# A change to a kernel

A Trainium2 kernel in Tile for eight cores. Each change is traced through the code before it is run; then its result is given, and at the end why.

## The inputs

From the reference program:

~~~python
kernel_name = 'mk_hybrid_d1_jaxref_r4_96247f'
~~~

The reference program's inputs, by name, type and shape, before any split over the cores:

~~~text
L0_attn_a_x: bfloat16 [16, 512, 256]
L0_attn_a_ln_gamma: bfloat16 [256]
L0_attn_a_ln_beta: bfloat16 [256]
L0_attn_a_Wq: bfloat16 [256, 256]
L0_attn_a_bq: bfloat16 [256]
L0_attn_a_Wk: bfloat16 [256, 256]
L0_attn_a_bk: bfloat16 [256]
L0_attn_a_Wv: bfloat16 [256, 256]
L0_attn_a_bv: bfloat16 [256]
L0_attn_a_Wo: bfloat16 [256, 256]
L0_attn_a_bo: bfloat16 [256]
L0_attn_b_Wq: bfloat16 [256, 256]
L0_attn_b_bq: bfloat16 [256]
L0_attn_b_Wk: bfloat16 [256, 256]
L0_attn_b_bk: bfloat16 [256]
L0_attn_b_Wv: bfloat16 [256, 256]
L0_attn_b_bv: bfloat16 [256]
L0_attn_b_Wo: bfloat16 [256, 256]
L0_attn_b_bo: bfloat16 [256]
L0_attn_b_pos_bias: bfloat16 [16, 1023]
L0_ffn_w_gate: bfloat16 [704, 256]
L0_ffn_w_up: bfloat16 [704, 256]
L0_ffn_w_down: bfloat16 [256, 704]
~~~

## The kernel

This version passes the check below. Parts that the changes do not touch are left out, as marked.

~~~python
import numpy as np
import ml_dtypes
import concourse.bass as bass
import concourse.tile as tile
from concourse import mybir
F32 = mybir.dt.float32
BF = mybir.dt.bfloat16
FP16 = mybir.dt.float16
U16 = mybir.dt.uint16
AF = mybir.ActivationFunctionType
ALU = mybir.AluOpType
AX = mybir.AxisListType
PSUM = bass.MemoryType.PSUM
D = 256
L = 512
# ... lines 16 to 18 left out
EPS = 1e-5
NEG = -1.0e9
PFX_A = "L0_attn_a_"
PFX_B = "L0_attn_b_"
# ... lines 23 to 26 left out
def _bf(a):
    return np.asarray(a, np.float32).astype(ml_dtypes.bfloat16)
def _consts():
    c = {}
    c["ident"] = _bf(np.eye(128))
    j64 = np.zeros((128, 64))
    for p in range(128):
        j64[p, 63 - p % 64] = 1.0
    c["j64"] = _bf(j64)
    neg = np.zeros((128, 2, 128))
    i64 = np.zeros((128, 64))
    for p in range(128):
        i64[p, p % 64] = 1.0
        for cc in range(2):
            neg[p, cc, : 64 * cc + p % 64] = NEG
    c["negm"] = _bf(neg.reshape(128, 256))
    c["i64"] = _bf(i64)
    dsel = np.zeros((128, 2, 4, 32))
    sel = np.zeros((128, 4, 2, 128))
    for q in range(4):
        for r in range(4):
            for cc in range(2):
                dsel[32 * r + 16, cc, q, cc * 16 + 4 * q + r] = 1.0
                sel[cc * 16 + 4 * q + r, q, cc, 32 * r : 32 * r + 16] = 1.0
    c["dsel"] = _bf(dsel.reshape(128, 256))
    c["sel"] = _bf(sel.reshape(128, 8 * 128))
    blk = np.zeros((128, 128))
    for p in range(128):
# ... lines 55 to 61 stand in the diff
    rope = np.concatenate([np.cos(fr).T[m], np.sin(fr).T[m]], axis=1).astype(np.float32)
# ... lines 63 to 87 stand in the diff
    nc = k.nc
# ... lines 89 to 175 stand in the diff
                nc.gpsimd.tensor_copy(
                    tp[:, o, :].rearrange("p (h e) -> p h e", e=32)[:, :, 0:16], t[:, o, :].rearrange("p (h e) -> p h e", e=16)
# ... lines 178 to 184 stand in the diff
            nk = 2
        pad = n in ("Wq", "Wk")
# ... lines 187 to 196 stand in the diff
                    wt[:, kk, :].rearrange("p (h e) -> p h e", e=32)[:, :, 0:16], ps[:, kk, :].rearrange("p (h e) -> p h e", e=16)
                )
# ... lines 199 to 229 stand in the diff
    v = nc.vector
    ab = sp.tile([P, C, N], BF, name="qab" + nm)
    v.tensor_scalar(ab[:].bitcast(U16), src[:].bitcast(U16), 0x7FFF, None, ALU.bitwise_and)
    sc = sp.tile([P, C, nb], F32, name="qsc" + nm)
    v.tensor_reduce(sc[:], ab[:].rearrange("p c (b t) -> p c b t", t=16), AX.X, ALU.max)
    v.tensor_scalar(sc[:], sc[:], 1.0 / 6.0, 1e-12, ALU.mult, ALU.max)
    rs = sp.tile([P, C, nb], F32, name="qrs" + nm)
    v.reciprocal(rs[:], sc[:])
    v.tensor_scalar(rs[:], rs[:], 2.0**-14, None, ALU.mult)
    v.tensor_scalar(sc[:], sc[:], 2.0**14, None, ALU.mult)
    xs = sp.tile([P, C, N], FP16, name="qxs" + nm)
    out = sp.tile([P, C, N], BF, name="qout" + nm)
    for c in range(C):
        v.tensor_tensor(
            xs[:, c, :].rearrange("p (b t) -> p b t", t=16),
            src[:, c, :].rearrange("p (b t) -> p b t", t=16),
            rs[:, c, :].unsqueeze(2).to_broadcast([P, nb, 16]),
            ALU.mult,
        )
    q = ab[:].bitcast(U16)
    v.tensor_scalar(q, xs[:].bitcast(U16), -0.25, 1.0 / 512.0, ALU.add, ALU.mult)
    v.tensor_scalar(xs[:].bitcast(U16), q, 512.0, None, ALU.mult)
    for c in range(C):
        v.tensor_tensor(
            out[:, c, :].rearrange("p (t b) -> p b t", t=16),
            xs[:, c, :].rearrange("p (b t) -> p b t", t=16),
            sc[:, c, :].unsqueeze(2).to_broadcast([P, nb, 16]),
            ALU.mult,
        )
    return out
def load_ffn(k, ins):
    nc, sp = k.nc, k.prep
    pid = nc.sync.partition_id()
    k.rawgu = sp.tile([88, 2, D], BF, name="raw_gu")
    for w, n in enumerate(("gate", "up")):
        src = ins["L0_ffn_w_" + n][:, :].rearrange("(b c tt) f -> c tt b f", c=8, tt=2)
        for tt in range(2):
            nc.sync.dma_start(out=k.rawgu[tt * 44 : (tt + 1) * 44, w, :], in_=src[bass.ds(pid, 1), tt])
    k.rawd = sp.tile([32, 1, FF], BF, name="raw_d")
    src = ins["L0_ffn_w_down"][:, :].rearrange("(b c tt) f -> c tt b f", c=8, tt=2)
    for tt in range(2):
        nc.sync.dma_start(out=k.rawd[tt * 16 : (tt + 1) * 16, 0, :], in_=src[bass.ds(pid, 1), tt])
def prep_ffn(k):
    nc, cp, sp = k.nc, k.const, k.prep
# ... lines 274 to 282 stand in the diff
            o = w * 176 + kk * 88
            nc.tensor.transpose(ps[:, o : o + 88], qgu[:, w, kk * 128 : (kk + 1) * 128], k.ident[0:88, 0:88])
    for c in range(6):
        n = 128 if c < 5 else 64
# ... lines 287 to 296 stand in the diff
        inc = cc.remote_dma_broadcast_einops(k.wall[:], mine[:], remote_sem=recv, repeat="R p f -> S p R f")
        cc.wait_inc(recv, inc, acquire=[k.wall[:]])
def w_gu(k, w, kk, n0):
    o = w * 176 + kk * 88
    return k.wall[:, n0 // 88 : n0 // 88 + 4, o : o + 88]
def w_down(k, c, n):
    return k.wall[0:n, :, 352 + 32 * c : 384 + 32 * c]
# ... lines 304 to 316 stand in the diff
def transpose_in(k, src, xt, n0, eng):
    nc = k.nc
    n = src.shape[1]
# ... lines 320 to 326 stand in the diff
    else:
        nc.vector.tensor_copy(dst, ps[:])
def proj(k, xt, w, ch, name):
    nc = k.nc
    ps = mm_tile(k, [128, L], F32, name)
    for kk in range(2):
        nc.tensor.matmul(ps[:], lhsT=w[:, kk, ch * 128 : (ch + 1) * 128], rhs=xt[:, kk, :], start=kk == 0, stop=kk == 1)
    return ps
def proj_v(k, xt, wv, bv, vp):
    nc = k.nc
    for j in range(0, 4, 2):
        ps = mm_tile(k, [128, 2, D], F32, "pv")
        for jj in range(2):
            for kk in range(2):
                nc.tensor.matmul(
                    ps[:, jj, :],
                    lhsT=xt[:, kk, (j + jj) * 128 : (j + jj + 1) * 128],
                    rhs=wv[:, kk, :],
                    start=kk == 0,
# ... lines 346 to 348 left out
        nc.vector.tensor_copy(
            vp[:, j : j + 2, :].rearrange("p j (h e) -> p j h e", e=32)[:, :, :, 0:16],
            ps[:].rearrange("p j (h e) -> p j h e", e=16),
        )
def qk_a(k, st):
    nc = k.nc
    xt = st.xt
    q = k.work.tile([128, 2, L], BF, name="qA", tag="q")
    kt = k.work.tile([128, 4, 2, L], BF, name="kA", tag="k")
    kv = [kt[:, p] for p in range(4)]
    for ch in range(2):
        for i, n in enumerate(("Wq", "Wk")):
            p0 = proj(k, xt, k.wA[n], ch, "p0")
            t1 = k.work.tile([128, L], F32, name="rt1", tag="rt1")
            nc.vector.scalar_tensor_tensor(t1[:], p0[:], k.bA[:, 4 * i + ch : 4 * i + ch + 1], k.cosT, ALU.add, ALU.mult)
            p1 = proj(k, xt, k.wA[n + "r"], ch, "p1")
            t2 = k.work.tile([128, L], F32, name="rt2", tag="rt2")
            nc.vector.scalar_tensor_tensor(t2[:], p1[:], k.bA[:, 4 * i + 2 + ch : 4 * i + 3 + ch], k.sinT, ALU.add, ALU.mult)
            if n == "Wq":
                nc.gpsimd.tensor_tensor(q[:, ch, :], t1[:], t2[:], ALU.add)
            else:
# ... lines 370 to 377 stand in the diff
    xt = st.xt
    q = k.work.tile([128, 4, L], BF, name="qB", tag="q")
    kt = k.work.tile([128, 2, 4, L], BF, name="kB", tag="k")
    for c in range(4):
        p0 = mm_tile(k, [128, L], F32, "p0")
        for kk in range(2):
            nc.tensor.matmul(
                p0[:], lhsT=k.wB["Wq"][:, kk, c * 128 : (c + 1) * 128], rhs=xt[:, kk, :], start=kk == 0, stop=False, skip_group_check=True
# ... lines 386 to 399 stand in the diff
    nc = k.nc
    q0 = ih * HL
    if kind == "A":
        kc, qc = st.kv[2 * quad + p][:, ch], st.q[:, ch]
    else:
        kc, qc = st.kv[p][:, 2 * ch + quad], st.q[:, 2 * ch + quad]
    for c in range(2):
        for x in range(2):
            rows = slice(64 * x, 64 * x + 64)
            nc.tensor.matmul(
                s[64 * c : 64 * c + 64, x, i0:HL],
                lhsT=kc[rows, jb * 128 + 64 * c : jb * 128 + 64 * c + 64],
                rhs=qc[rows, q0 + i0 : q0 + HL],
                start=True,
                stop=kind == "A" and jb // 2 != ih,
                tile_position=(64 * x, 64 * c),
            )
    if kind == "A" and jb // 2 != ih:
        return
    for c in range(2):
        for x in range(2):
            rows = slice(64 * x, 64 * x + 64)
# ... lines 422 to 429 left out
def attention(k, kind, st, vp, ih):
# ... lines 431 to 433 left out
    def pv(o, pt, ch, jb, i0):
        for quad in range(2):
            for r in range(4):
                h = ch * 8 + (4 * (r // 2) + 2 * quad + r % 2 if kind == "A" else 4 * quad + r)
                nc.tensor.matmul(
                    o[32 * r : 32 * r + 32, quad, i0:HL],
                    lhsT=vp[:, jb, 32 * h : 32 * h + 32],
                    rhs=pt[:, 4 * quad + r, i0:HL],
                    start=(jb == 0 and quad == 0),
                    stop=(jb == nj - 1 and quad == 1),
                    tile_position=(0, 32 * r),
                    skip_group_check=True,
                )
        if jb == nj - 1:
            nc.scalar.copy(ob[:, 2 * ch : 2 * ch + 2, :], o[:])
            if ch == 1:
                st.done[ih] = ob
    for ch in range(2):
        o = k.po.tile([128, 2, HL], F32, name="o")
        for jb in range(nj):
            i0 = max(0, jb * 128 - ih * HL) if kind == "A" else 0
            pt = k.ppool.tile([128, 8, HL], BF, name="pt")
            for quad in range(2):
                for p in range(2):
# ... lines 458 to 464 stand in the diff
                    k.pvq.append(lambda o=o, pt=pt, c=ch, j=jb, z=i0: pv(o, pt, c, j, z))
                yield
# ... lines 467 to 474 stand in the diff
    for c in range(2):
        for q in range(4):
            nc.tensor.matmul(den[:], lhsT=k.dsel[:, c, q, :], rhs=ob[:, q, c * 128 : (c + 1) * 128], start=n == 0, stop=n == 7)
            n += 1
# ... lines 479 to 484 stand in the diff
        for q in range(2):
            for c in range(2):
                nc.tensor.matmul(
# ... lines 488 to 500 stand in the diff
            nc.tensor.matmul(ps[:, i, :], lhsT=on[:, q, i * 128 : (i + 1) * 128], rhs=wo[:, q, :], start=q == 0, stop=False)
        nc.tensor.matmul(ps[:, i, :], lhsT=k.ones[0:1, 0:128], rhs=bo[:], start=False, stop=True)
# ... lines 503 to 533 stand in the diff
    st.res = k.resid.tile([128, 4, D], F32, name="resA", tag="r")
    for i in range(4):
        g.tensor_scalar(
            st.res[:, i, :].rearrange("p (t b) -> p t b", t=16),
            xin[:, i, :].rearrange("p (b t) -> p t b", t=16),
            r1[:, i : i + 1],
            nm[:, i : i + 1],
            ALU.mult,
            ALU.add,
        )
# ... lines 544 to 563 stand in the diff
    qp = k.qpool
    ab = qp.tile([128, n, width], BF, name="ab" + nm)
    nc.vector.tensor_scalar(ab[:].bitcast(U16), src[:].bitcast(U16), 0x7FFF, None, ALU.bitwise_and)
    wdt = width
    while wdt > nb:
        hf = wdt // 2
        nc.vector.tensor_tensor(ab[:, :, 0:hf], ab[:, :, 0:hf], ab[:, :, hf:wdt], ALU.max)
        wdt = hf
    sc = qp.tile([128, n, nb], F32, name="sc" + nm)
    nc.vector.tensor_scalar(sc[:], ab[:, :, 0:nb], post / 6.0, 1e-12, ALU.mult, ALU.max)
    rs = qp.tile([128, n, nb], F32, name="rs" + nm)
    nc.vector.reciprocal(rs[:], sc[:])
    rsb = qp.tile([128, n, nb], BF, name="rsb" + nm)
    nc.vector.tensor_scalar(rsb[:], rs[:], post * 2.0**-14, None, ALU.mult)
    scb = qp.tile([128, n, nb], BF, name="scb" + nm)
    nc.vector.tensor_scalar(scb[:], sc[:], 2.0**14, None, ALU.mult)
    xs = src[:].bitcast(FP16)
    def v4(t):
        return t.rearrange("p n (t b) -> p n t b", t=16)
    def bc(t):
        return t[:].unsqueeze(2).to_broadcast([128, n, 16, nb])
# ... lines 585 to 607 stand in the diff
            if tail:
                g = k.ps.tile([128, 2, L], F32, name="s")[:, 0, 0:352]
            else:
                g = mm_tile(k, [128, 352], F32, "g")[:, :]
            u = mm_tile(k, [128, 352], F32, "u")[:, :]
            for w, ps in ((0, g), (1, u)):
                for kk in range(2):
                    nc.tensor.matmul(
                        ps, lhsT=xt[:, kk, ii * 128 : (ii + 1) * 128], rhs=w_gu(k, w, kk, n0), start=kk == 0, stop=kk == 1
                    )
            if tail:
                sg = k.work.tile([128, 352], BF, name="sgt", tag="sg")
                nc.scalar.activation(sg[:], g, AF.Silu)
            else:
                th = k.work.tile([128, 352], F32, name="th", tag="th")
                nc.scalar.activation(th[:], g, AF.Tanh, scale=0.5)
# ... lines 624 to 669 stand in the diff
    k.tc, k.nc = tc, nc
    x = ins["L0_attn_a_x"]
# ... lines 672 to 678 stand in the diff
        tc.tile_pool(name="qpool", bufs=2) as k.qpool,
        tc.tile_pool(name="ps", bufs=2, space=PSUM) as k.ps,
        tc.tile_pool(name="po", bufs=1, space=PSUM) as k.po,
# ... lines 682 to 709 stand in the diff
        def epi_b(b, ih):
            if ih == 0:
                stage(b, "x3")
            yield from epilogue(k, st[b], ih, k.wB["Wo"], k.boB, st[b].x2, st[b].x3)
        def ffn1(b, ih):
            if ih == 0:
                stage(b, "x2")
# ... lines 717 to 723 stand in the diff
                    d[:].rearrange("p (t b) -> p t b", t=16),
# ... lines 725 to 745 stand in the diff
    spans = ((0, 6), (6, 8))
    every = [nc.dram_tensor(f"every{n}", [128, 8, (b - a) * D], BF) for n, (a, b) in enumerate(spans)]
    def send(cc, n, sem):
        a, b = spans[n]
        mine = obf[:, a:b, :].rearrange("p i f -> p (i f)")
        return cc.remote_dma_broadcast_einops(every[n][:, :, :], mine, remote_sem=sem, repeat="R p f -> S p R f")
    def store(n):
        a, b = spans[n]
        for r in range(8):
            eng = nc.sync if r % 2 == 0 else nc.scalar
            eng.dma_start(out=o[r, :, a:b, :], in_=every[n][:, r, :].rearrange("p (i f) -> p i f", f=D))
    with tc.collective(replica_groups=[list(range(8))], shared_outs=[e[:, :, :] for e in every], sems=2) as cc:
        s0, s1 = cc.sems
        inc0 = send(cc, 0, s0)
        last()
        cc.wait_inc(s0, inc0, acquire=[every[0][:, :, :]])
        store(0)
        inc1 = send(cc, 1, s1)
        cc.wait_inc(s1, inc1, acquire=[every[1][:, :, :]])
        store(1)
~~~

## The check

Each version is built for the chip and then run in the instruction-level simulator with its race detector on. The run must end, and the outputs must be finite and agree with the reference within bounds. A version can fail by a data race, a semaphore race, a deadlock, NaN or inf, wrong values, a read of memory that it has not written, or a refusal by the build. The simulator fills memory that was never written with NaN and refuses most reads of bytes that still belong to an earlier tile. Tile gives a tile its slot at its first write; tiles of one tag take their slots in the order in which the code first writes them, while other ready work may be reordered; a deadlock over slots is found when the kernel is built. The race detector takes semaphore waits and drains, with what follows from them, as order. Queue order serves between TensorE's matmuls and transposes, except in the row-tile case below; on another engine it does not order a compute instruction's write after an earlier compute instruction's read, whatever the distance. It also counts as data races, when nothing orders them, two engines on one PSUM bank and 32-partition quadrant, reads included; two matmuls from different row tiles of one tiling mode into one bank and quadrant; and two Pool instructions in which different Q7 cores both read or both write the same 16 partitions, the cores being counted from each operand's start partition. A wait on an engine's compute instruction covers its earlier compute instructions. Most reads of SBUF or PSUM bytes last written under another tensor's name are refused, padding included.

## Change 1, to the kernel above

~~~diff
--- before.py
+++ after.py
@@ -55,7 +55,7 @@
         if p % 32 < 16:
             blk[p, p // 32 * 32 + 16] = -STAND_BETA * 4.0
     c["blk"] = _bf(blk)
-    c["ones"] = _bf(np.ones((128, L)))
+    c["ones"] = _bf(np.ones((128, 128)))
     inv = 1.0 / 10000.0 ** (np.arange(0, 16, 2, dtype=np.float32) / 16)
     fr = np.arange(L, dtype=np.float32)[:, None] * inv[None, :].astype(np.float32)
     m = (np.arange(128) % 16) // 2
@@ -63,25 +63,38 @@
     p = np.arange(128)
     masks = [(p // 16) % 4 == e for e in range(4)] + [(p // 32) % 2 == e for e in range(2)]
     masks = np.stack(masks, axis=1).astype(np.float32)
-    c["f32c"] = np.concatenate([rope, masks, -0.5 * np.ones((128, 4), np.float32)], axis=1)
+    c["rope"] = rope
+    c["small"] = np.concatenate([masks, -0.5 * np.ones((128, 4), np.float32)], axis=1)
     return c
 class Ctx:
     pass
 def load_consts(k):
     nc, cp = k.nc, k.const
     cs = _consts()
-    for name, arr in cs.items():
-        d = nc.inline_tensor(arr, name="cst_" + name)
-        t = cp.tile(list(arr.shape), F32 if arr.dtype == np.float32 else BF, name="c_" + name)
-        nc.scalar.dma_start(out=t[:], in_=d[:, :])
-        setattr(k, name, t)
-    k.dsel = k.dsel[:].rearrange("p (c q m) -> p c q m", c=2, q=4)
-    k.sel = k.sel[:].rearrange("p (q c m) -> p q c m", q=4, c=2)
-    k.cosT = k.f32c[:, 0:L]
-    k.sinT = k.f32c[:, L : 2 * L]
-    k.mA = [k.f32c[:, 2 * L + e : 2 * L + e + 1] for e in range(4)]
-    k.mB = [k.f32c[:, 2 * L + 4 + e : 2 * L + 5 + e] for e in range(2)]
-    k.mhalf = k.f32c[:, 2 * L + 6 : 2 * L + 10]
+    first = ("ident", "ones")
+    later = ("i64", "negm", "j64", "dsel", "sel", "blk")
+    for group, names in (("c0", first), ("c1", later)):
+        arr = np.concatenate([cs[n] for n in names], axis=1)
+        d = nc.inline_tensor(arr, name="cst_" + group)
+        t = cp.tile(list(arr.shape), BF, name=group)
+        k.loads[group] = lambda t=t, d=d: nc.scalar.dma_start(out=t[:], in_=d[:, :])
+        o = 0
+        for n in names:
+            w = cs[n].shape[1]
+            setattr(k, n, t[:, o : o + w])
+            o += w
+    for n in ("rope", "small"):
+        d = nc.inline_tensor(cs[n], name="cst_" + n)
+        t = cp.tile(list(cs[n].shape), F32, name=n)
+        k.loads[n] = lambda t=t, d=d: nc.scalar.dma_start(out=t[:], in_=d[:, :])
+        setattr(k, n, t)
+    k.dsel = k.dsel.rearrange("p (c q m) -> p c q m", c=2, q=4)
+    k.sel = k.sel.rearrange("p (q c m) -> p q c m", q=4, c=2)
+    k.cosT = k.rope[:, 0:L]
+    k.sinT = k.rope[:, L : 2 * L]
+    k.mA = [k.small[:, e : e + 1] for e in range(4)]
+    k.mB = [k.small[:, 4 + e : 5 + e] for e in range(2)]
+    k.mhalf = k.small[:, 6:10]
 def mm_tile(k, shape, dt, name):
     return k.pmm.tile(shape, dt, name=name, tag="mm")
 def row_to_col(k, dst_ap, row_ap):
@@ -89,87 +102,107 @@
     n = row_ap.shape[1] // 128
     ps = mm_tile(k, [128, n], F32, "r2c")
     for i in range(n):
-        nc.tensor.matmul(ps[:, i : i + 1], lhsT=row_ap[:, i * 128 : (i + 1) * 128], rhs=k.one32[:], start=True, stop=True)
+        nc.tensor.matmul(
+            ps[:, i : i + 1], lhsT=row_ap[:, i * 128 : (i + 1) * 128], rhs=k.ones[0:1, 0:1], start=True, stop=True
+        )
     nc.vector.tensor_copy(dst_ap, ps[:, :])
 def prep_a(k, ins):
     nc, cp, sp = k.nc, k.const, k.prep
-    w = {}
-    for n in ("Wq", "Wk", "Wv"):
-        t = sp.tile([128, 2, D], BF, name="raw_" + n, tag="raw", bufs=4)
-        nc.sync.dma_start(out=t[:], in_=ins[PFX_A + n][:, :].rearrange("(k p) o -> p k o", p=128))
-        w[n] = t
-    gam = sp.tile([128, 2], BF, name="gam")
-    bet = sp.tile([128, 2], BF, name="bet")
-    rows = sp.tile([1, 4 * D], BF, name="rowsA", tag="rows")
-    nc.scalar.dma_start(out=gam[:], in_=ins[PFX_A + "ln_gamma"][:].rearrange("(k p) -> p k", p=128))
-    nc.scalar.dma_start(out=bet[:], in_=ins[PFX_A + "ln_beta"][:].rearrange("(k p) -> p k", p=128))
-    for i, n in enumerate(("bq", "bk", "bv", "bo")):
-        nc.scalar.dma_start(out=rows[:, i * D : (i + 1) * D], in_=ins[PFX_A + n][:].rearrange("(a f) -> a f", a=1))
-    gam32 = sp.tile([128, 2], F32, name="gam32")
-    nc.vector.tensor_copy(gam32[:], gam[:])
-    k.one32 = cp.tile([1, 1], F32, name="one32")
-    nc.vector.memset(k.one32[:], 1.0)
     k.wA = {}
     for n in ("Wq", "Wk", "Wv"):
-        t = cp.tile([128, 2, D], BF, name="wA_" + n)
-        for kk in range(2):
-            if n == "Wq":
-                nc.vector.tensor_scalar(t[:, kk, :], w[n][:, kk, :], gam32[:, kk : kk + 1], 0.25, ALU.mult, ALU.mult)
-            else:
-                nc.vector.tensor_scalar(t[:, kk, :], w[n][:, kk, :], gam32[:, kk : kk + 1], None, ALU.mult)
-        k.wA[n] = t
-        if n != "Wv":
-            r = cp.tile([128, 2, D], BF, name="wAr_" + n)
-            tv = t[:].rearrange("p k (m two) -> p k m two", two=2)
-            rv = r[:].rearrange("p k (m two) -> p k m two", two=2)
-            nc.scalar.mul(rv[:, :, :, 0], tv[:, :, :, 1], -1.0)
-            nc.scalar.copy(rv[:, :, :, 1], tv[:, :, :, 0])
-            k.wA[n + "r"] = r
-    brow = sp.tile([1, 4 * D], F32, name="browA", tag="brow")
+        k.wA[n] = cp.tile([128, 2, D], BF, name="wA_" + n)
+    k.brow = sp.tile([1, 8, 128], BF, name="browA", tag="browA")
     k.bvA = cp.tile([1, D], BF, name="bvA")
-    for i, n in enumerate(("Wq", "Wk", "Wv")):
-        ps = mm_tile(k, [1, D], F32, "brow")
-        for kk in range(2):
-            nc.tensor.matmul(ps[:], lhsT=bet[:, kk : kk + 1], rhs=w[n][:, kk, :], start=kk == 0, stop=kk == 1)
-        if n == "Wv":
-            nc.vector.tensor_tensor(k.bvA[:], ps[:], rows[:, 2 * D : 3 * D], ALU.add)
-        else:
-            dst = brow[:, 2 * i * D : (2 * i + 1) * D]
-            rot = brow[:, (2 * i + 1) * D : (2 * i + 2) * D].rearrange("a (m two) -> a m two", two=2)
-            nc.vector.tensor_tensor(dst, ps[:], rows[:, i * D : (i + 1) * D], ALU.add)
-            if n == "Wq":
-                nc.vector.tensor_scalar(dst, dst, 0.25, None, ALU.mult)
-            dv = dst.rearrange("a (m two) -> a m two", two=2)
-            nc.vector.tensor_scalar(rot[:, :, 0], dv[:, :, 1], -1.0, None, ALU.mult)
-            nc.vector.tensor_copy(rot[:, :, 1], dv[:, :, 0])
-    k.bA = cp.tile([128, 8], F32, name="bA")
-    row_to_col(k, k.bA[:], brow[:, :])
-    wo = sp.tile([128, 4, D], BF, name="raw_Wo", tag="wopad")
+    k.gam = cp.tile([128, D], BF, name="gam")
+    k.bet = cp.tile([128, D], BF, name="bet")
+    def ld_w(n):
+        nc.sync.dma_start(out=k.wA[n][:], in_=ins[PFX_A + n][:, :].rearrange("(k p) o -> p k o", p=128))
+    def ld_row(dst, n):
+        nc.sync.dma_start(out=dst, in_=ins[PFX_A + n][:].rearrange("(a f) -> a f", a=1))
+    def ld_bcast(dst, n):
+        src = ins[PFX_A + n][:]
+        nc.scalar.dma_start(out=dst[:], in_=bass.AP(src.tensor, src.offset, [[0, 128], [1, D]]))
+    k.loads["small"]()
+    ld_bcast(k.gam, "ln_gamma")
+    ld_bcast(k.bet, "ln_beta")
+    k.loads["c0"]()
+    k.loads["rope"]()
+    for i, n in enumerate(("q", "k")):
+        ld_w("W" + n)
+        ld_row(k.brow[:, 4 * i : 4 * i + 2, :].rearrange("a c f -> a (c f)"), "b" + n)
+    ld_w("Wv")
+    ld_row(k.bvA[:], "bv")
+    k.loads["c1"]()
+def bias_a(k):
+    nc = k.nc
+    for n in ("Wq", "Wk"):
+        t = k.wA[n]
+        r = k.const.tile([128, 2, D], BF, name="wAr_" + n)
+        tv = t[:].rearrange("p k (m two) -> p k m two", two=2)
+        rv = r[:].rearrange("p k (m two) -> p k m two", two=2)
+        nc.scalar.mul(rv[:, :, :, 0], tv[:, :, :, 1], -1.0)
+        nc.gpsimd.tensor_copy(rv[:, :, :, 1], tv[:, :, :, 0])
+        k.wA[n + "r"] = r
+    v = k.brow[:].rearrange("a (i j c) (m two) -> a i j (c m) two", i=2, j=2, two=2)
+    nc.vector.tensor_scalar(v[:, :, 1, :, 0], v[:, :, 0, :, 1], -1.0, None, ALU.mult)
+    nc.vector.tensor_copy(v[:, :, 1, :, 1], v[:, :, 0, :, 0])
+    k.bA = k.const.tile([128, 8], F32, name="bA")
+    row_to_col(k, k.bA[:], k.brow[:].rearrange("a c f -> a (c f)"))
+def load_wo(k, ins):
+    nc, cp, sp = k.nc, k.const, k.prep
+    k.rawWo = wo = sp.tile([128, 4, D], BF, name="raw_Wo", tag="wopad")
     nc.gpsimd.memset(wo[:], 0.0)
     src = ins[PFX_A + "Wo"][:, :].rearrange("(c x u p d) o -> x p d c u o", c=2, x=2, u=2, p=2)
     for r in range(4):
         for c in range(2):
             nc.sync.dma_start(out=wo[32 * r : 32 * r + 16, 2 * c : 2 * c + 2, :], in_=src[r // 2, r % 2][:, c])
+    k.rowboA = sp.tile([1, D], BF, name="rowboA")
+    nc.sync.dma_start(out=k.rowboA[:], in_=ins[PFX_A + "bo"][:].rearrange("(a f) -> a f", a=1))
+def prep_wo(k):
+    nc, cp, wo = k.nc, k.const, k.rawWo
     k.woA = cp.tile([128, 4, D], BF, name="woA")
     for q in range(4):
-        nc.scalar.copy(k.woA[:, q, :].rearrange("p (t b) -> p t b", t=16), wo[:, q, :].rearrange("p (b t) -> p t b", t=16))
-    k.boA = perm_row(k, "A", rows[:, 3 * D : 4 * D])
+        nc.gpsimd.tensor_copy(k.woA[:, q, :].rearrange("p (t b) -> p t b", t=16), wo[:, q, :].rearrange("p (b t) -> p t b", t=16))
+    k.boA = perm_row(k, "A", k.rowboA[:])
+    yield 0.0, 0.0, 2.5
 def perm_row(k, tagn, row):
     out = k.const.tile([1, D], BF, name="bo" + tagn)
     k.nc.vector.tensor_copy(out[:].rearrange("a (t b) -> a t b", t=16), row.rearrange("a (b t) -> a t b", t=16))
     return out
-def prep_b(k, ins):
+def load_b(k, ins):
     nc, cp, sp = k.nc, k.const, k.prep
-    k.wB = {}
+    k.rawB = {}
     for n in ("Wq", "Wk", "Wv", "Wo"):
-        t = sp.tile([128, 2, D], BF, name="rawB_" + n, tag="raw", bufs=4)
+        t = sp.tile([128, 2, D], BF, name="rawB_" + n)
         src = ins[PFX_B + n]
         if n == "Wo":
             for kk in range(2):
-                nc.sync.dma_start(
-                    out=t[:, kk, :],
-                    in_=src[:, :].rearrange("(b t) f -> t b f", t=16)[8 * kk : 8 * kk + 8],
-                )
+                nc.sync.dma_start(out=t[:, kk, :], in_=src[:, :].rearrange("(b t) f -> t b f", t=16)[8 * kk : 8 * kk + 8])
+        else:
+            nc.sync.dma_start(out=t[:], in_=src[:, :].rearrange("(k p) f -> p k f", p=128))
+        k.rawB[n] = t
+    k.rowsB = sp.tile([1, 3 * D], BF, name="rowsB")
+    for i, n in enumerate(("bq", "bk", "bo")):
+        nc.sync.dma_start(out=k.rowsB[:, i * D : (i + 1) * D], in_=ins[PFX_B + n][:].rearrange("(a f) -> a f", a=1))
+    k.bvB = cp.tile([1, D], BF, name="bvB")
+    nc.sync.dma_start(out=k.bvB[:], in_=ins[PFX_B + "bv"][:].rearrange("(a f) -> a f", a=1))
+    base = ins[PFX_B + "pos_bias"][:, :]
+    k.T = []
+    for c in range(8):
+        t = cp.tile([128, 960], BF, name=f"T{c}")
+        for g in range(2):
+            src = bass.AP(base.tensor, base.offset + (4 * (c // 2) + c % 2 + 2 * g) * 1023, [[1, 64], [1, 960]])
+            nc.sync.dma_start(out=t[64 * g : 64 * g + 64, :], in_=src)
+        k.T.append(t)
+def prep_b(k):
+    nc, cp, sp = k.nc, k.const, k.prep
+    k.wB = {}
+    rows = k.rowsB
+    prow = sp.tile([1, 4 * D], BF, name="prowB")
+    nc.gpsimd.memset(prow[:], 0.0)
+    for n in ("Wq", "Wk", "Wv", "Wo"):
+        t = k.rawB[n]
+        if n == "Wo":
             tp = sp.tile([128, 2, 512], BF, name="padB_" + n, tag="wopad")
             nc.gpsimd.memset(tp[:], 0.0)
             for o in range(2):
@@ -178,7 +211,6 @@
                 )
             nk = 4
         else:
-            nc.sync.dma_start(out=t[:], in_=src[:, :].rearrange("(k p) f -> p k f", p=128))
             tp = sp.tile([128, 2, D], BF, name="permB_" + n, tag="perm")
             for o in range(2):
                 nc.gpsimd.tensor_copy(tp[:, o, :].rearrange("p (t b) -> p t b", t=16), t[:, o, :].rearrange("p (b t) -> p t b", t=16))
@@ -187,10 +219,11 @@
         wt = cp.tile([128, nk, 512 if pad else D], BF, name="wB_" + n)
         if pad:
             nc.gpsimd.memset(wt[:], 0.0)
+        yield 0.0, 0.0, 4.0
         ps = mm_tile(k, [128, nk, D], BF, "wBt")
         for kk in range(nk):
             for o in range(2):
-                nc.tensor.transpose(ps[:, kk, o * 128 : (o + 1) * 128], tp[:, o, kk * 128 : (kk + 1) * 128], k.ident[:])
+                nc.tensor.transpose(ps[:, kk, o * 128 : (o + 1) * 128], tp[:, o, kk * 128 : (kk + 1) * 128], k.ident)
         if pad:
             for kk in range(2):
                 nc.vector.tensor_copy(
@@ -199,31 +232,17 @@
         else:
             nc.vector.tensor_copy(wt[:], ps[:])
         k.wB[n] = wt
-        yield
-    rows = sp.tile([1, 3 * D], BF, name="rowsB", tag="rowsB")
-    prow = sp.tile([1, 4 * D], F32, name="prowB", tag="brow")
-    nc.vector.memset(prow[:], 0.0)
-    for i, n in enumerate(("bq", "bk", "bo")):
-        nc.sync.dma_start(out=rows[:, i * D : (i + 1) * D], in_=ins[PFX_B + n][:].rearrange("(a f) -> a f", a=1))
+        yield 0.4, 0.6, 1.0
     for i, n in enumerate(("bq", "bk")):
         pv = prow[:, i * 512 : (i + 1) * 512].rearrange("a (h e) -> a h e", e=32)
         nc.vector.tensor_copy(pv[:, :, 0:16], rows[:, i * D : (i + 1) * D].rearrange("a (h e) -> a h e", e=16))
         if n == "bk":
             nc.vector.memset(pv[:, :, 16:17], 1.0)
-    k.bvB = cp.tile([1, D], BF, name="bvB")
-    nc.sync.dma_start(out=k.bvB[:], in_=ins[PFX_B + "bv"][:].rearrange("(a f) -> a f", a=1))
     k.bB = cp.tile([128, 8], F32, name="bB")
+    yield 0.0, 0.5, 1.0
     row_to_col(k, k.bB[:], prow[:, :])
     k.boB = perm_row(k, "B", rows[:, 2 * D : 3 * D])
-    yield
-    base = ins[PFX_B + "pos_bias"][:, :]
-    k.T = []
-    for c in range(8):
-        t = cp.tile([128, 960], BF, name=f"T{c}")
-        for g in range(2):
-            src = bass.AP(base.tensor, base.offset + (4 * (c // 2) + c % 2 + 2 * g) * 1023, [[1, 64], [1, 960]])
-            nc.sync.dma_start(out=t[64 * g : 64 * g + 64, :], in_=src)
-        k.T.append(t)
+    yield 0.4, 0.3, 0.0
 def quant_w(k, src, P, C, N, nm):
     nc, sp = k.nc, k.prep
     nb = N // 16
@@ -274,9 +293,9 @@
     mine = sp.tile([128, 544], BF, name="wmine")
     nc.gpsimd.memset(mine[:, 512:544], 0.0)
     qgu = quant_w(k, k.rawgu, 88, 2, D, "gu")
-    yield
+    yield 0.0, 3.5, 0.0
     qd = quant_w(k, k.rawd, 32, 1, FF, "d")
-    yield
+    yield 0.0, 3.5, 0.8
     ps = mm_tile(k, [128, 544], BF, "wt")
     for w in range(2):
         for kk in range(2):
@@ -287,10 +306,10 @@
         nc.tensor.transpose(ps[0:n, 352 + 32 * c : 384 + 32 * c], qd[:, 0, c * 128 : c * 128 + n], k.ident[0:32, 0:32])
     nc.scalar.copy(mine[:, 0:512], ps[:, 0:512])
     nc.scalar.copy(mine[0:64, 512:544], ps[0:64, 512:544])
-    yield
+    yield 0.6, 0.0, 1.0
     k.wall = cp.tile([128, 8, 544], BF, name="wall")
     share_weights(k, mine)
-    yield
+    yield 0.0, 0.0, 0.0
 def share_weights(k, mine):
     with k.tc.collective(replica_groups=[list(range(8))], shared_outs=[k.wall[:]], sems=1) as cc:
         (recv,) = cc.sems
@@ -304,13 +323,13 @@
 def ln_stats(k, tiles):
     nc = k.nc
     n = len(tiles)
-    st = k.small.tile([128, n, 6], F32, name="bnst")
-    mv = k.small.tile([128, n, 2], F32, name="bnmv")
+    st = k.sm.tile([128, n, 6], F32, name="bnst")
+    mv = k.sm.tile([128, n, 2], F32, name="bnmv")
     for i in range(n):
         nc.vector.bn_stats(st[:, i, :], tiles[i])
         nc.vector.bn_aggr(mv[:, i, :], st[:, i, :])
-    ve = k.small.tile([128, n], F32, name="bnve")
-    rstd = k.small.tile([128, n], F32, name="bnrs")
+    ve = k.sm.tile([128, n], F32, name="bnve")
+    rstd = k.sm.tile([128, n], F32, name="bnrs")
     nc.gpsimd.tensor_scalar(ve[:], mv[:, :, 1], EPS, None, ALU.add)
     nc.gpsimd.tensor_tensor(rstd[:], ve[:], k.mhalf[:, 0:n], ALU.pow)
     return mv, rstd
@@ -320,7 +339,7 @@
     ps = mm_tile(k, [128, 2, n * 128], BF, "tin")
     for i in range(n):
         for kk in range(2):
-            nc.tensor.transpose(ps[:, kk, i * 128 : (i + 1) * 128], src[:, i, kk * 128 : (kk + 1) * 128], k.ident[:])
+            nc.tensor.transpose(ps[:, kk, i * 128 : (i + 1) * 128], src[:, i, kk * 128 : (kk + 1) * 128], k.ident)
     dst = xt[:, :, n0 * 128 : (n0 + n) * 128]
     if eng == "act":
         nc.scalar.copy(dst, ps[:])
@@ -370,8 +389,8 @@
                 kr = k.work.tile([128, L], BF, name="kr", tag="kr")
                 nc.gpsimd.tensor_tensor(kr[:], t1[:], t2[:], ALU.add)
                 for p in range(4):
-                    nc.vector.tensor_scalar(kv[p][:, ch, :], kr[:], k.mA[p], None, ALU.mult)
-            yield
+                    (nc.gpsimd if p % 2 else nc.vector).tensor_scalar(kv[p][:, ch, :], kr[:], k.mA[p], None, ALU.mult)
+            yield 0.9, 1.4, 0.0
     st.q, st.kv = q, kv
 def qk_b(k, st):
     nc = k.nc
@@ -386,14 +405,15 @@
             )
         sq = k.work.tile([128, L], BF, name="sq", tag="sq")
         nc.scalar.activation(sq[:], p0[:], AF.Square, bias=k.bB[:, c : c + 1])
-        nc.tensor.matmul(p0[:], lhsT=k.blk[:], rhs=sq[:], start=False, stop=True, skip_group_check=True)
-        nc.vector.tensor_scalar(q[:, c, :], p0[:], k.bB[:, c : c + 1], 0.25, ALU.add, ALU.mult)
         p1 = proj(k, xt, k.wB["Wk"], c, "p1")
         kr = k.work.tile([128, L], BF, name="kr", tag="kr")
         nc.scalar.activation(kr[:], p1[:], AF.Identity, bias=k.bB[:, 4 + c : 5 + c])
         for p in range(2):
-            nc.vector.tensor_scalar(kt[:, p, c, :], kr[:], k.mB[p], None, ALU.mult)
-        yield
+            nc.gpsimd.tensor_scalar(kt[:, p, c, :], kr[:], k.mB[p], None, ALU.mult)
+        yield 0.9, 0.0, 0.6
+        nc.tensor.matmul(p0[:], lhsT=k.blk, rhs=sq[:], start=False, stop=True, skip_group_check=True)
+        nc.vector.tensor_scalar(q[:, c, :], p0[:], k.bB[:, c : c + 1], 0.25, ALU.add, ALU.mult)
+        yield 0.3, 0.4, 0.0
     st.q, st.kv = q, [kt[:, p] for p in range(2)]
 HL = L // 2
 def scores(k, kind, st, s, ch, jb, ih, i0, quad, p):
@@ -458,7 +478,7 @@
                     s = k.ps.tile([128, 2, L], F32, name="s")
                     scores(k, kind, st, s, ch, jb, ih, i0, quad, p)
                     b = 4 * quad + p
-                    nc.scalar.activation(pt[:, b : b + 3 : 2, i0:HL], s[:, :, i0:HL], AF.Exp)
+                    nc.scalar.activation(pt[:, b : b + 3 : 2, i0:HL], s[:, :, i0:HL], AF.Exp, scale=0.25 if kind == "A" else 1.0)
                 if quad == 0 and k.pvq:
                     k.pvq.pop(0)()
                 if quad == 1:
@@ -467,8 +487,10 @@
 def flush(k):
     while k.pvq:
         k.pvq.pop(0)()
-def normalise(k, st, ih):
-    nc = k.nc
+def epilogue(k, st, ih, wo, bo, res, dst):
+    nc = k.nc
+    while st.done[ih] is None:
+        yield None
     ob = st.done[ih]
     den = mm_tile(k, [32, 128], F32, "den")
     n = 0
@@ -479,6 +501,7 @@
     rdb = k.work.tile([32, 128], BF, name="rdb", tag="rdb")
     with nc.allow_low_precision("bf16 softmax normaliser"):
         nc.vector.reciprocal(rdb[:], den[:])
+    yield 0.5, 0.9, 0.4
     on = k.work.tile([128, 4, HL], BF, name="on", tag="on")
     for ch in range(2):
         rb = mm_tile(k, [128, 2, HL], F32, "rb")
@@ -488,13 +511,7 @@
                     rb[:, q, c * 128 : (c + 1) * 128], lhsT=k.sel[0:32, 2 * ch + q, c, :], rhs=rdb[:], start=True, stop=True
                 )
         nc.vector.tensor_tensor(on[:, 2 * ch : 2 * ch + 2, :], ob[:, 2 * ch : 2 * ch + 2, :], rb[:], ALU.mult)
-    return on
-def epilogue(k, st, ih, wo, bo, res, dst):
-    nc = k.nc
-    while st.done[ih] is None:
-        yield
-    on = normalise(k, st, ih)
-    yield
+    yield 0.5, 1.2, 0.3
     ps = mm_tile(k, [128, 2, D], F32, "op")
     for i in range(2):
         for q in range(4):
@@ -503,31 +520,41 @@
     sl = slice(2 * ih, 2 * ih + 2)
     nc.vector.tensor_tensor(dst[:, sl, :], ps[:], res[:, sl, :], ALU.add)
     st.done[ih] = None
-    yield
 def pro_a(k, b, st):
     nc = k.nc
     xin = k.xin[b]
-    mv, rstd = ln_stats(k, [xin[:, i, :] for i in range(4)])
-    t = k.small.tile([128, 4], F32, name="lt")
-    r12 = k.small.tile([128, 4], F32, name="lr12")
-    r1 = k.small.tile([128, 4], F32, name="lr1")
-    nm = k.small.tile([128, 4], F32, name="lnm")
     g = nc.gpsimd
-    g.tensor_tensor(t[:], rstd[:], rstd[:], ALU.mult)
-    g.tensor_tensor(t[:], t[:], mv[:, :, 1], ALU.mult)
-    g.tensor_scalar(t[:], t[:], EPS, None, ALU.add)
+    sts = k.sm.tile([128, 4, 6], F32, name="bnst")
+    mv = k.sm.tile([128, 4, 2], F32, name="bnmv")
+    for i in range(4):
+        nc.vector.bn_stats(sts[:, i, :], xin[:, i, :])
+        nc.vector.bn_aggr(mv[:, i, :], sts[:, i, :])
+    t = k.sm.tile([128, 4], F32, name="lt")
+    r12 = k.sm.tile([128, 4], F32, name="lr12")
+    g.tensor_scalar(t[:], mv[:, :, 1], 1.0 + EPS, EPS * EPS, ALU.mult, ALU.add)
     g.tensor_tensor(r12[:], t[:], k.mhalf, ALU.pow)
-    g.tensor_tensor(r12[:], r12[:], rstd[:], ALU.mult)
+    xg = k.resid.tile([128, 4, D], F32, name="xgA", tag="r")
     xh = k.work.tile([128, 4, D], BF, name="xhA", tag="xh")
     for i in range(4):
-        nc.vector.tensor_scalar(xh[:, i, :], xin[:, i, :], mv[:, i, 0:1], r12[:, i : i + 1], ALU.subtract, ALU.mult)
-    yield
+        nc.vector.scalar_tensor_tensor(xg[:, i, :], xin[:, i, :], mv[:, i, 0:1], k.gam[:], ALU.subtract, ALU.mult)
+    for i in range(4):
+        nc.vector.scalar_tensor_tensor(xh[:, i, :], xg[:, i, :], r12[:, i : i + 1], k.bet[:], ALU.mult, ALU.add)
+    yield 0.0, 5.0, 1.5
+    nc.gpsimd.memset(k.vp[b][:], 1.0)
     st.xt = k.work.tile([128, 2, L], BF, name="xtA", tag="xt")
     transpose_in(k, xh, st.xt, 0, "act")
-    yield
+    if b == 0:
+        bias_a(k)
+    yield 0.5, 0.0, 1.3
     yield from qk_a(k, st)
     proj_v(k, st.xt, k.wA["Wv"], k.bvA, k.vp[b])
-    yield
+    yield 1.0, 1.2, 0.2
+    ve = k.sm.tile([128, 4], F32, name="lve")
+    rstd = k.sm.tile([128, 4], F32, name="lrs")
+    r1 = k.sm.tile([128, 4], F32, name="lr1")
+    nm = k.sm.tile([128, 4], F32, name="lnm")
+    g.tensor_scalar(ve[:], mv[:, :, 1], EPS, None, ALU.add)
+    g.tensor_tensor(rstd[:], ve[:], k.mhalf, ALU.pow)
     g.tensor_scalar(r1[:], rstd[:], 1.0, None, ALU.add)
     g.tensor_tensor(nm[:], mv[:, :, 0], rstd[:], ALU.mult)
     g.tensor_scalar(nm[:], nm[:], -1.0, None, ALU.mult)
@@ -544,20 +571,24 @@
 def ln_perm(k, x, ih, nm):
     nc = k.nc
     mv, rstd = ln_stats(k, [x[:, 2 * ih + i, :] for i in range(2)])
-    xh = k.work.tile([128, 2, D], BF, name="xh" + nm, tag="xh2")
+    xh = k.work.tile([128, 2, D], BF, name="xh" + nm, tag="xh" + nm)
     for i in range(2):
         nc.vector.tensor_scalar(xh[:, i, :], x[:, 2 * ih + i, :], mv[:, i, 0:1], rstd[:, i : i + 1], ALU.subtract, ALU.mult)
     return xh
 def pro_b(k, b, st):
+    while not st.x2done[0] or not hasattr(k, "boB"):
+        yield None
     st.xt = k.work.tile([128, 2, L], BF, name="xtB", tag="xt")
     for ih in range(2):
+        while not st.x2done[ih]:
+            yield None
         xh = ln_perm(k, st.x2, ih, "B")
-        yield
+        yield 0.0, 1.5, 1.6
         transpose_in(k, xh, st.xt, 2 * ih, "dve")
-        yield
+        yield 0.25, 0.3, 0.4
     yield from qk_b(k, st)
     proj_v(k, st.xt, k.wB["Wv"], k.bvB, k.vp[b])
-    yield
+    yield 1.0, 1.2, 0.0
 def quant_act(k, src, n, width, nm, post=1.0):
     nc = k.nc
     nb = width // 16
@@ -585,23 +616,18 @@
     nc.vector.tensor_tensor(v4(xs), v4(src[:]), bc(rsb), ALU.mult)
     nc.vector.tensor_scalar(src[:].bitcast(U16), src[:].bitcast(U16), MAGIC, MAGIC, ALU.add, ALU.subtract)
     xq = ab
-    for i in range(n):
-        nc.gpsimd.tensor_tensor(
-            xq[:, i, :].rearrange("p (t b) -> p t b", t=16),
-            xs[:, i, :].rearrange("p (t b) -> p t b", t=16),
-            scb[:, i, :].unsqueeze(1).to_broadcast([128, 16, nb]),
-            ALU.mult,
-        )
+    nc.vector.tensor_tensor(v4(xq[:]), v4(xs), bc(scb), ALU.mult)
     return xq
 def ffn_gen(k, x, ih, emit, tail=False):
     nc = k.nc
     xh = ln_perm(k, x, ih, "F")
-    yield
     xq = quant_act(k, xh, 2, D, "x")
-    yield
+    yield 0.7, 4.2, 1.8
+    while not hasattr(k, "wall"):
+        yield None
     xt = k.work.tile([128, 2, HL], BF, name="xtF", tag="xtf")
     transpose_in(k, xq, xt, 0, "dve")
-    yield
+    yield 0.25, 0.35, 0.4
     h = k.qpool.tile([128, 2, FF], BF, name="h")
     for ii in range(2):
         for n0 in range(0, FF, 352):
@@ -624,46 +650,34 @@
                 sg = k.work.tile([128, 352], F32, name="sg", tag="sg")
                 nc.vector.scalar_tensor_tensor(sg[:], th[:], 1.0, g, ALU.add, ALU.mult)
             nc.vector.tensor_tensor(h[:, ii, n0 : n0 + 352], sg[:], u, ALU.mult)
-            yield
+            if ii == 0 or n0 == 0:
+                yield 0.65, 0.5 if tail else 0.9, 0.0
     hq = quant_act(k, h, 2, FF, "h", post=1.0 if tail else 0.5)
-    yield
+    yield 0.65, 4.8, 0.8
+    hts = []
     for ii in range(2):
         ps = mm_tile(k, [128, 6, 128], BF, "ht")
         for c in range(6):
             n = 128 if c < 5 else 64
-            nc.tensor.transpose(ps[0:n, c, :], hq[:, ii, c * 128 : c * 128 + n], k.ident[:])
-        ht = k.work.tile([128, 6, 128], BF, name="htT", tag="ht")
+            nc.tensor.transpose(ps[0:n, c, :], hq[:, ii, c * 128 : c * 128 + n], k.ident)
+        ht = k.work.tile([128, 6, 128], BF, name="htT", tag="ht", bufs=4)
         nc.scalar.copy(ht[:, 0:5, :], ps[:, 0:5, :])
         nc.scalar.copy(ht[0:64, 5, :], ps[0:64, 5, :])
-        yield
+        hts.append(ht)
+        yield 0.4, 0.0, 0.8 * ii
+    for ii, ht in enumerate(hts):
         d = mm_tile(k, [128, D], F32, "dn")
         for c in range(6):
             n = 128 if c < 5 else 64
             nc.tensor.matmul(d[:], lhsT=ht[0:n, c, :], rhs=w_down(k, c, n), start=c == 0, stop=c == 5)
         emit(2 * ih + ii, d)
-        yield
+        yield 0.7, 0.35, 0.0
 def run(gen):
     for _ in gen:
         pass
 def chain(*gens):
     for g in gens:
         yield from g
-def merge(main, n_main, other, n_other):
-    i = j = 0
-    live = True
-    for _ in main:
-        i += 1
-        while live and j * n_main < i * n_other:
-            try:
-                next(other)
-                j += 1
-            except StopIteration:
-                live = False
-    if live:
-        k = 0
-        for _ in other:
-            k += 1
-            assert k < 1000
 def kernel(tc, ins, outs):
     nc = tc.nc
     k = Ctx()
@@ -672,7 +686,7 @@
     with (
         tc.tile_pool(name="const", bufs=1) as k.const,
         tc.tile_pool(name="prep", bufs=1) as k.prep,
-        tc.tile_pool(name="small", bufs=3) as k.small,
+        tc.tile_pool(name="sm", bufs=3) as k.sm,
         tc.tile_pool(name="work", bufs=2) as k.work,
         tc.tile_pool(name="resid", bufs=5) as k.resid,
         tc.tile_pool(name="ppool", bufs=3) as k.ppool,
@@ -682,28 +696,32 @@
         tc.tile_pool(name="pmm", bufs=3, space=PSUM) as k.pmm,
     ):
         k.pvq = []
+        k.loads = {}
         k.xin = []
         for b in range(2):
-            t = k.const.tile([128, 4, D], BF, name=f"xin{b}")
-            nc.sync.dma_start(out=t[:], in_=x[b].rearrange("(i p) f -> p i f", p=128))
-            k.xin.append(t)
+            k.xin.append(k.const.tile([128, 4, D], BF, name=f"xin{b}"))
         load_consts(k)
-        k.vp = []
-        for b in range(2):
-            t = k.const.tile([128, 4, 512], BF, name=f"vp{b}")
-            nc.gpsimd.memset(t[:], 1.0)
-            k.vp.append(t)
+        def ld_x(b):
+            nc.sync.dma_start(out=k.xin[b][:], in_=x[b].rearrange("(i p) f -> p i f", p=128))
+        ld_x(0)
         prep_a(k, ins)
+        ld_x(1)
         load_ffn(k, ins)
+        load_wo(k, ins)
+        load_b(k, ins)
+        k.vp = [k.const.tile([128, 4, 512], BF, name=f"vp{b}") for b in range(2)]
         obf = k.const.tile([128, 8, D], BF, name="obf")
         st = [Ctx(), Ctx()]
         for s_ in st:
             s_.done = [None, None]
+            s_.x2done = [False, False]
         def stage(b, name):
             t = k.resid.tile([128, 4, D], F32, name=name, tag="r")
             setattr(st[b], name, t)
             return t
         def epi_a(b, ih):
+            while not hasattr(k, "boA"):
+                yield None
             if ih == 0:
                 stage(b, "x1")
             yield from epilogue(k, st[b], ih, k.woA, k.boA, st[b].res, st[b].x1)
@@ -717,7 +735,8 @@
             def emit(i, d):
                 nc.vector.tensor_tensor(st[b].x2[:, i, :], d[:], st[b].x1[:, i, :], ALU.add)
             yield from ffn_gen(k, st[b].x1, ih, emit)
-        def ffn2(b, ih, tail=False):
+            st[b].x2done[ih] = True
+        def ffn2(b, ih):
             def emit(i, d):
                 nc.vector.tensor_tensor(
                     obf[:, 4 * b + i, :].rearrange("p (b t) -> p t b", t=16),
@@ -725,21 +744,91 @@
                     st[b].x3[:, i, :].rearrange("p (t b) -> p t b", t=16),
                     ALU.add,
                 )
-            yield from ffn_gen(k, st[b].x3, ih, emit, tail)
+            yield from ffn_gen(k, st[b].x3, ih, emit, b == 1 and ih == 1)
         def att(kind, b, ih):
             return attention(k, kind, st[b], k.vp[b], ih)
-        run(pro_a(k, 0, st[0]))
-        merge(att("A", 0, 0), 8, pro_a(k, 1, st[1]), 10)
-        merge(att("A", 0, 1), 16, chain(prep_ffn(k), epi_a(0, 0), prep_b(k, ins)), 14)
-        merge(att("A", 1, 0), 8, chain(epi_a(0, 1), ffn1(0, 0)), 16)
-        merge(att("A", 1, 1), 16, chain(ffn1(0, 1), pro_b(k, 0, st[0])), 22)
-        merge(att("B", 0, 0), 16, chain(epi_a(1, 0), epi_a(1, 1), ffn1(1, 0)), 20)
-        merge(att("B", 0, 1), 16, chain(ffn1(1, 1), pro_b(k, 1, st[1])), 22)
-        merge(att("B", 1, 0), 16, chain(epi_b(0, 0), epi_b(0, 1), ffn2(0, 0)), 20)
-        merge(att("B", 1, 1), 16, chain(ffn2(0, 1), epi_b(1, 0), ffn2(1, 0)), 30)
-        flush(k)
-        run(epi_b(1, 1))
-        gather(k, outs, obf, lambda: run(ffn2(1, 1, True)))
+        def half(epi, ffn, b, ih):
+            return chain(epi(b, ih), ffn(b, ih))
+        fa = [[Stream(half(epi_a, ffn1, b, ih), True, 600 - 200 * ih) for ih in range(2)] for b in range(2)]
+        fb = [[Stream(half(epi_b, ffn2, b, ih), True, 200 - 200 * ih) for ih in range(2)] for b in range(2)]
+        pb = [Stream(pro_b(k, b, st[b]), False, 800) for b in range(2)]
+        prep = Stream(chain(prep_ffn(k), prep_wo(k)))
+        prepb = Stream(prep_b(k))
+        pa1 = Stream(pro_a(k, 1, st[1]))
+        with tc.manual_schedule(engines={mybir.EngineType.PE, mybir.EngineType.Pool}):
+            run(pro_a(k, 0, st[0]))
+            sched = Sched(
+                k,
+                [
+                    (att("A", 0, 0), ()),
+                    (att("A", 0, 1), ()),
+                    (att("A", 1, 0), (pa1,)),
+                    (att("A", 1, 1), ()),
+                    (att("B", 0, 0), (pb[0],)),
+                    (att("B", 0, 1), ()),
+                    (att("B", 1, 0), (pb[1],)),
+                    (att("B", 1, 1), ()),
+                ],
+                [pa1, prep, *fa[0], prepb, pb[0], *fa[1], pb[1], *fb[0], *fb[1]],
+            )
+            sched.run()
+            flush(k)
+            sched.finish(fb[0])
+        gather(k, outs, obf, lambda: sched.finish(fb[1]))
+class Stream:
+    def __init__(self, gen, limited=False, boost=0):
+        self.gen, self.limited, self.boost = gen, limited, boost
+        self.ready, self.done = 0.0, False
+class Sched:
+    MAIN_PE, MAIN_ACT = 0.65, 0.96
+    def __init__(self, k, mains, streams):
+        self.k, self.mains, self.streams = k, mains, streams
+        self.pe = self.dve = self.act = 0.0
+    def eligible(self):
+        out, limited = [], 0
+        for s in self.streams:
+            if s.done:
+                continue
+            if s.limited:
+                limited += 1
+                if limited > 2:
+                    continue
+            out.append(s)
+        return out
+    def step(self, s):
+        self.pe = max(self.pe, s.ready)
+        try:
+            with self.k.tc.high_priority(offset=s.boost):
+                r = next(s.gen)
+        except StopIteration:
+            s.done = True
+            return True
+        if r is None:
+            s.ready = self.pe + 0.5
+            return False
+        pe, dve, extra = r
+        self.pe += pe
+        if dve:
+            self.dve = max(self.pe, self.dve) + dve
+            s.ready = self.dve + extra
+        else:
+            s.ready = self.pe + extra
+        return True
+    def finish(self, needs):
+        idle = 0
+        while not all(s.done for s in needs):
+            s = min(self.eligible(), key=lambda s: s.ready)
+            idle = 0 if self.step(s) else idle + 1
+            assert idle < 100, "streams blocked"
+    def run(self):
+        for main, needs in self.mains:
+            self.finish(needs)
+            for _ in main:
+                self.pe = max(self.pe + self.MAIN_PE, self.act - self.MAIN_ACT)
+                self.act = max(self.act, self.pe) + self.MAIN_ACT
+                for s in self.eligible():
+                    if s.ready <= self.pe:
+                        self.step(s)
 def gather(k, outs, obf, last):
     nc, tc = k.nc, k.tc
     o = outs[0][:, :, :].rearrange("a (i p) f -> (a i) p f", p=128).rearrange("(r i) p f -> r p i f", r=8)
~~~

### Trace

1. Hunks, in order.
 - `ones` shrinks to [128,128]; `f32c` splits into `rope` and `small`.
 - `load_consts` packs bf16 constants into tiles `c0` and `c1`, with deferred loads.
 - `prep_a` loads raw weights; gamma and beta become [128,D] broadcasts; `bias_a`, `load_wo`, `prep_wo`, `load_b` split off; `browA`/`prowB` become bf16.
 - `prep_b`, `prep_ffn` yield cost triples.
 - Pool `small` becomes `sm`; some mask products move to Pool; the `blk` matmul moves past a yield; A's Exp gets `scale=0.25`.
 - `pro_a` has a new LN form, with `xg` on tag `r` (5 slots); `vp` memset moves there.
 - `ffn_gen`: `ht` gets 4 slots, all transposes precede the down matmuls.
 - `merge` gives way to `Stream`/`Sched`, with PE and Pool in manual order.
 - The call before `gather` changes; `gather` itself does not.

2. Constants: `k.ones` is columns 128..255 of `c0`, 128 wide. The printed uses are `k.ones[0:1, 0:128]` and `k.ones[0:1, 0:1]`, inside it. `k.small` as a tile does not clash, since the pool is `k.sm`. `small` holds 6 masks and then 4 columns of -0.5, and `mhalf` is 6:10. These agree.

3. Algebra of A. The old r12 was (v+e)^-.5 · (v/(v+e)+e)^-.5 = (v + e·v + e²)^-.5. The new `t` is v·(1+EPS) + EPS·EPS, raised to -0.5: the same. Gamma multiplies in `xg`, beta adds in `xh`, so raw weights and biases are right. The 0.25 leaves Wq and bq and enters `scale=0.25`; the mask becomes -2.5e8, whose exponential is still 0. B keeps 0.25 in `q`.

4. `brow` [1,8,128]: q fills rows 0–1, k rows 4–5; the view `(i j c)` with j=1 is rows 2–3 and 6–7, written by `v[:, :, 1, :, 0]` and `v[:, :, 1, :, 1]`. `row_to_col` gives column 4i+ch and rotated column 4i+2+ch, as `qk_a` reads. Both matmul operands are bf16. Each start clears bits in the bank but not data, and no column accumulates.

5. Can tag `wopad` (one slot) deadlock, now that Pool is in program order? `raw_Wo` is last read by Pool copies in `prep_wo`; `padB_Wo` is first written by a Pool memset in the fourth weight of `prep_b`. If the latter were traced first, Pool would wait on itself. Running `Sched.run` by hand: at main step 1, pe=.65, `prep` becomes ready at 9.15, `prepb` at 4.65. Step 7: `prepb` second yield, ready 10.75. Step 11: `prep` second, ready 15.89. Step 12: Wk, ready 14.84. Step 17: Wk transposes. Step 18: `prep` transposes. Step 19: `wall`, and Wv begins, ready 22.25. Step 20: `prep_wo` is traced. Wo in `prepb` comes later, after Wv's second half, so the order is safe.

6. Tag `r`, five slots: res0, res1, x1_0, x2_0, x1_1 can live together. x2_1 needs a sixth only if res0 lives, but res0 ends with `epi_a(0,1)`, whose attention output precedes batch 1's. x3_0 comes when at most one earlier limited stream remains, with res1, x1_1, x2_0, x2_1 live: five.

7. Limited streams: at most two run, so `h`, `abx`, `abh` and `xtf` need two and `ht` four. `p0` held across the yield in `qk_b` takes one of three `mm` slots; no other printed stream holds an mm tile across a yield, and Tile allocates from free slots, so PE can proceed. The slot count of `ob` is left out, so it is not judged.

8. Tile marks: `wall` is assigned in the same resumption as `share_weights`; `boB` is the last thing `prep_b` sets, after bB and all wB. `vp` memset precedes `proj_v` in `pro_a`. These names are written before their readers.

9. Tail. Before, `merge(att("B", 1, 1), 16, chain(ffn2(0, 1), epi_b(1, 0), ffn2(1, 0)), 30)` drained its chain, so obf tiles 0–5 were all written before `gather`. Now the lines are `flush(k)`, `sched.finish(fb[0])`, `gather(k, outs, obf, lambda: sched.finish(fb[1]))`. `gather` runs `inc0 = send(cc, 0, s0)` before `last()`, and `spans = ((0, 6), (6, 8))` makes that send read `obf[:, 0:6, :]`. The write index is `obf[:, 4 * b + i, :]`, with i = 2·ih+ii: tiles 4 and 5 come from ffn2(1,0), that is fb[1][0]. Does anything require fb[1][0] to be finished by then? `finish(needs)` stops when all of fb[0] is done; fb[1][0] only advances incidentally.

10. Could it finish by chance? fb[1][0] waits for `st.done[0]` of batch 1, set by the last pv of B(1,0), which is popped at the start of B(1,1); it also waits for a limited place. B(1,1) has 16 main steps. The stream's latency through `ready` is about 0.5+1.3, 0.5+1.5, 0.7+6.0, 0.25+0.75, three times 0.65+0.9, 0.65+5.6, 0.4+0.4+0.8, then two down steps near 1.05: about 27 without contention. Main steps advance pe by 0.65 each plus stream PE work (under 12 for two streams), or at 0.96 each by ACT: at most about 20. So the down emits of fb[1][0] are not reached in B(1,1).

11. Does `finish(fb[0])` then carry it through? fb[0][1] has its attention output from the first pops of B(1,0), sixteen main steps ahead of fb[1][0]. It ends well before fb[1][0]; when both of fb[0] are done the loop returns at once. The emit into tiles 4 and 5 is thus traced inside `last()`, after the send.

12. Effect: dependencies follow trace order, so the first broadcast has no earlier writer for obf columns of tiles 4 and 5, and the later emit is ordered after it as a write after a read. `obf` is a fresh single-slot const tile with no memset in the printed lines. The send reads 2×256 bf16 per partition never written, which the simulator holds as NaN; `store(0)` would carry these to the output. The second send covers only 6:8 and cannot mend it.

13. Weighing: the schedule is fixed by the cost model, so the early send stands on every run. The deadlock suspicions closed on the printed lines. The forecast is a read of never-written memory at the first broadcast, with NaN in the output as its consequence if the read itself is not refused.

Verdict before the run: it reads memory that it has not written, or goes out of bounds (chance of passing: 6 in 100).

### Result

The version read memory that it had not written, or went out of bounds.

~~~text
concourse.bass_interp.WorkerFailure: Worker process crashed during simulation: 3 (exit code 1), 8 (exit code 1)
Worker 3 raised RuntimeError: Attempt to read data for sbuf tensor obf_214 (id: 39) accessed memory that's partially uninitialized
(The other workers' errors are in this exception's `raised`, and on stderr.)
~~~

## Trying a fix

Steps 9 to 12 found it. Worker 3's message names `obf_214`, the tile that `send(cc, 0, s0)` reads over 0:6; "partially uninitialized" fits columns 4 and 5, unwritten because `sched.finish(fb[0])` does not require `fb[1][0]`. Worker 8 also crashed, but its message is not shown.

~~~diff
--- before.py
+++ after.py
@@ -774,5 +774,5 @@
             sched.run()
             flush(k)
-            sched.finish(fb[0])
+            sched.finish([*fb[0], fb[1][0]])
         gather(k, outs, obf, lambda: sched.finish(fb[1]))
 class Stream:
~~~

The three named streams write obf tiles 0 to 5 before `gather` is traced, so the first send depends on all its writers. `fb[1][1]` may advance further under the manual order, but `fb[1][0]` is listed first and stages `x3`; two limited streams still fit the slots, and `last()` finishes the rest. The remaining risk is a race or wrong value elsewhere in the large change, hidden by the early crash. Chance of passing: 84 in 100.

The patched version passed the check.

The run confirms that the failing read is gone and that no fault behind it stops the check; the patched version was not run on a chip. The patch cures the fault by requiring only the streams that write the first send's six tiles. It gives up tracing the rest of `fb[1][0]` after that send, which the kernel before the change did not do either. The run tested the change as a whole, so no single hunk is proven alone.

## Why change 1 failed

The deciding rule is that a send waits only for writers traced before it, and the code's trace order gives it.

A chip would be harmed, by the code: stale SBUF bytes would go out and `store(0)` would write them to the output, with no later store to those tiles.

The trace in hindsight. Step 9 decided it, with 11 and 12 following it to the read.

False numbers, all in step 10. "about 27": the listed terms sum to 26.10, and 24.00 to the first emit, which comes before the down yields. "under 12 for two streams": one half's PE terms sum to 6.75, two to 13.50. "at most about 20": its own 16 × 0.65 + 12 is 22.40. The margin was thinner than claimed, and step 11's "well before" was not counted.

The failing run settles that the send met unwritten bytes. The deadlock closures of steps 5 to 7 are borne out by the build having reached simulation, and again by the patched version, which keeps PE and Pool in manual order. The slots of `ob` rested on left-out lines. The pass also bears out the constants, algebra and bias layout of steps 2 to 4, as far as the check's bounds reach.

To carry over. When a scheduler replaces a fixed drain, list which slices of a buffer the remaining finish call guarantees, and compare them with every slice the next send reads.
